# A change to a kernel

A Trainium2 kernel in raw Bass. Each change is traced through the code before it is run; then its result is given, and at the end why.

## The inputs

From the reference program:

~~~python
kernel_name = 'mk_xattn_ffn_d1_seqx_r2_3bbf11'
~~~

The reference program's inputs, by name, type and shape:

~~~text
x: float32 [8, 512, 512]
ctx_1024: float32 [8, 512, 512]
mask_BxS2_bf1: bool [8, 512]
L0_xattn_Wq: float32 [512, 512]
L0_xattn_bq: float32 [512]
L0_xattn_Wk: float32 [512, 512]
L0_xattn_bk: float32 [512]
L0_xattn_Wv: float32 [512, 512]
L0_xattn_bv: float32 [512]
L0_xattn_Wo: float32 [512, 512]
L0_xattn_bo: float32 [512]
L0_ffn_Ws: float32 [512, 8]
L0_ffn_bs: float32 [8]
L0_ffn_W1: float32 [8, 512, 2048]
L0_ffn_b1: float32 [8, 2048]
L0_ffn_W2: float32 [8, 2048, 512]
L0_ffn_b2: float32 [8, 512]
~~~

## The kernel

This version passes the check below. Parts that the changes do not touch are left out, as marked.

~~~python
from contextlib import ExitStack
import concourse.bass as bass
from concourse import mybir
F32 = mybir.dt.float32
F32R = mybir.dt.float32r
BF16 = mybir.dt.bfloat16
F16 = mybir.dt.float16
I32 = mybir.dt.int32
U8 = mybir.dt.uint8
ALU = mybir.AluOpType
ACT = mybir.ActivationFunctionType
AX = mybir.AxisListType
P = 128
QUAD = 32
BANK = 512
MASKED = 2.0 ** 100
class Sem:
    def __init__(self, ctx, nc, name):
        self.sem = ctx.enter_context(nc.semaphore(name))
        self.count = 0
class Queues:
    def __init__(self):
        self.steps = {"pe": [], "act": [], "dve": [], "pool": [], "sp": []}
    def put(self, engine, waits, run, done=None, by=1):
        if done is not None:
            done.count += by
        self.steps[engine].append((list(waits), run, done, by))
        return None if done is None else (done, done.count)
    def emit(self, engine, handle):
        reached = {}
        for waits, run, done, by in self.steps[engine]:
            for sem, value in waits:
                if reached.get(id(sem), 0) < value:
                    handle.wait_ge(sem.sem, value)
                    reached[id(sem)] = value
            last = run(handle)
            if done is not None:
                last.then_inc(done.sem, by)
def attention_moe_kernel(nc, x, ctx_in, mask, Wq, bq, Wk, bk, Wv, bv, Wo, bo,
                         Ws, bs, W1, b1, W2, b2, out, hn_rows, mask_rows):
    B, S, D = x.shape
    SK = ctx_in.shape[1]
    E = Ws.shape[1]
    F = W1.shape[2]
    DH = QUAD
    H = D // DH
    N = B * S
    K = N // E
    DC = D // P
    TB = S // P
    KT = SK // P
    NT = N // P
    HG = P // DH
    GB = H // HG
    NG = B * GB
    SCALE = float(DH) ** -0.5
    EPS = 1e-5
    ROW = hn_rows.shape[1]
    assert S == SK == D == K == BANK and E == 8 and H == 16 and P == 8 * 16
    x_tok = x.rearrange("b s d -> (b s) d")
    ctx_tok = ctx_in.rearrange("b s d -> (b s) d")
    out_tok = out.rearrange("b s d -> (b s) d")
    q = Queues()
    put = q.put
    with ExitStack() as top:
        def sem(name):
            return Sem(top, nc, name)
        def sb(scope, name, shape, dt=F32):
            return scope.enter_context(nc.sbuf_tensor(name, shape, dt))
        NSC = 2
        ps_sc = [top.enter_context(nc.psum_tensor(f"ps_sc{i}", [P, BANK], F32)) for i in range(NSC)]
        ps_att = top.enter_context(nc.psum_tensor("ps_att", [P, BANK], F32))
        ps_den = top.enter_context(nc.psum_tensor("ps_den", [P, BANK], F32))
        ps_gen = [top.enter_context(nc.psum_tensor(f"ps_gen{i}", [P, BANK], F32)) for i in range(4)]
        ident = sb(top, "ident", [P, P])
# ... lines 76 to 78 left out
        put("pool", [], lambda e: e.memset(ident[:, :], 0.0), s_const)
        t_zero = (s_const, s_const.count)
        t_ident = put("pool", [t_zero], lambda e: e.affine_select(
            out=ident[:, :], in_=ident[:, :], compare_op=ALU.not_equal, fill=1.0, base=0,
            pattern=[[-1, P]], channel_multiplier=1), s_const)
        ROW_BANKS = (2, 3)
        gen_free = [[] for _ in range(4)]
        deferred = []
        def flush():
            while deferred:
                deferred.pop(0)()
        gen_turn = [1]
        gen_open = set()
        def take_bank(i=None):
            if i is None:
# ... lines 94 to 97 left out
                flush()
# ... lines 99 to 101 left out
        s_ev_act = sem("s_ev_act")
        s_ev_dve = sem("s_ev_dve")
        def raw(ap):
            return ap.bitcast(F32)
        def three(psum, pairs, e):
            n = len(pairs)
            for i, ((wh, wl), (mh, ml)) in enumerate(pairs):
                e.matmul(psum, lhsT=wh, rhs=mh, start=(i == 0), stop=False)
# ... lines 110 to 118 stand in the diff
            w_lo = {w: sb(p1, f"w{w}_lo", [P, DC, D], F32R) for w in "qkvo"}
            ws_sb = sb(p1, "ws_sb", [P, DC, QUAD])
            bs_b = sb(p1, "bs_b", [P, E])
            bo_b = sb(p1, "bo_b", [P, D])
            ones = sb(p1, "ones", [P, QUAD])
            bias_cols = sb(p1, "bias_cols", [P, 3 * DC])
            half = sb(p1, "half", [P, 1])
            keep_scale = sb(p1, "keep_scale", [P, B])
# ... lines 127 to 134 stand in the diff
            ROW_MASK, ROWS_MAX, ROWS_ALL = 3 * DH, 3 * DH + 1, 3 * DH + 3
            v_sb = sb(p1, "v_sb", [P, KT, D])
            NP_ = 6
            p_ring = [sb(p1, f"p_ring{i}", [P, S]) for i in range(NP_)]
            NX = 3
            x_in = [sb(p1, f"x_in{i}", [P, D]) for i in range(NX)]
            maxes = sb(p1, "maxes", [P, HG * TB])
            nmax = [sb(p1, f"nmax_{k}", [HG * TB, P], F32R) for k in ("hi", "lo")]
# ... lines 143 to 149 stand in the diff
            mv = [sb(p1, f"mv{i}", [P, 2]) for i in range(2)]
            rstd = [sb(p1, f"rstd{i}", [P, 1]) for i in range(2)]
            rt_max = sb(p1, "rt_max", [P, TB])
            rt_sum = sb(p1, "rt_sum", [P, TB])
            ones_b = hnT[0:B, 0, :]
            mask_u8 = hnT[0:B, 1, :].bitcast(U8)
            bias_rows = hnT[0:3 * DC, 2, :]
            mask_neg = rden[0:B, :]
            put("pool", [], lambda e: e.memset(ones[:, :], 1.0), s_const)
            put("pool", [], lambda e: e.memset(half[:, :], -0.5), s_const)
            for i in range(NST):
                put("pool", [(s_const, s_const.count)], lambda e, i=i: e.memset(raw(kst[i][ROW_MASK:P, :, :]), 1.0), s_const)
                put("pool", [(s_const, s_const.count)], lambda e, i=i: e.memset(raw(qst[i][ROW_MASK:P, :, :]), 1.0), s_const)
            t_const = (s_const, s_const.count)
            put("sp", [], lambda e: e.dma_start(ws_sb[:, :, 0:E], Ws.rearrange("(c p) n -> p c n", p=P)), s_bias_in, 16)
            put("sp", [], lambda e: e.dma_start(bs_b[:, :], bs.rearrange("(a n) -> a n", a=1).to_broadcast([P, E])), s_bias_in, 16)
            put("sp", [], lambda e: e.dma_start(bo_b[:, :], bo.rearrange("(a n) -> a n", a=1).to_broadcast([P, D])), s_bias_in, 16)
            for n, v in enumerate((bq, bk, bv)):
                put("sp", [], lambda e, n=n, v=v: e.dma_start(
                    bias_rows[n * DC:(n + 1) * DC, :], v.rearrange("(c p) -> c p", p=P)), s_bias_in, 16)
            put("sp", [], lambda e: e.dma_start(mask_u8, mask), s_bias_in, 16)
            t_bias_in = (s_bias_in, s_bias_in.count)
            t_ws0 = put("pool", [t_const], lambda e: e.memset(ws_sb[:, :, E:QUAD], 0.0), s_const)
            s_mask = sem("s_mask")
            t = put("dve", [t_bias_in], lambda e: e.tensor_scalar(
                mask_neg, mask_u8, 1.0, MASKED, ALU.subtract, ALU.mult), s_mask)
            s_mask_store = sem("s_mask_store")
            t_mask = put("sp", [t], lambda e: e.dma_start(raw(mask_rows), mask_neg), s_mask_store, 16)
            s_w_in = [sem(f"s_w_in{i}") for i in range(NP_)]
            s_w_hi, s_w_lo = sem("s_w_hi"), sem("s_w_lo")
            stage_free = [[] for _ in range(NP_)]
            t_w = {}
            n = 0
            for w, src in (("q", Wq), ("k", Wk), ("v", Wv), ("o", Wo)):
                for c in range(DC):
                    slot, n = n % NP_, n + 1
                    t_in = put("sp", stage_free[slot], lambda e, s=slot, c=c, src=src: e.dma_start(
                        p_ring[s][:, :], src[c * P:(c + 1) * P, :]),
                        s_w_in[slot], 16)
                    t_hi = put("act", [t_in], lambda e, s=slot, c=c, w=w: e.activation(
                        w_hi[w][:, c, :], p_ring[s][:, :], ACT.Copy), s_w_hi)
                    t_lo = put("dve", [t_in, t_hi], lambda e, s=slot, c=c, w=w: e.tensor_tensor(
                        w_lo[w][:, c, :], p_ring[s][:, :], raw(w_hi[w][:, c, :]), ALU.subtract), s_w_lo)
                    stage_free[slot] = [t_hi, t_lo]
                t_w[w] = [t_hi, t_lo]
            mask_any = sb(p1, "mask_any", [B, 1])
            mask_diag = sb(p1, "mask_diag", [B, B])
            s_any = sem("s_any")
            t_ones_b = put("dve", [], lambda e: e.memset(ones_b, SCALE), s_any)
            t_any = put("dve", [t_bias_in], lambda e: e.reduce_max(mask_any[:, :], mask_u8, AX.X), s_any)
            t_any = put("dve", [t_any, t_ident], lambda e: e.tensor_scalar(
                mask_diag[:, :], ident[0:B, 0:B], mask_any[:, 0:1], None, ALU.mult), s_any)
            bank, free = take_bank()
            t = put("pe", free + [t_any, t_ones_b], lambda e, bank=bank: e.matmul(
                ps_gen[bank][:, 0:B], lhsT=ones_b, rhs=mask_diag[:, :], start=True, stop=True), s_gen)
            t_keep = put("dve", [t], lambda e, bank=bank: e.tensor_copy(keep_scale[:, :], ps_gen[bank][:, 0:B]), s_ev_dve)
            gen_free[bank] = [t_keep]
            bank, free = take_bank()
            t = put("pe", free + [t_bias_in, t_ident], lambda e, bank=bank: e.transpose(
                ps_gen[bank][:, 0:3 * DC], bias_rows, ident[0:3 * DC, 0:3 * DC]), s_gen)
            t_bias = put("dve", [t], lambda e, bank=bank: e.tensor_copy(bias_cols[:, :], ps_gen[bank][:, 0:3 * DC]), s_ev_dve)
            gen_free[bank] = [t_bias]
            x_in_free = [[] for _ in range(NX)]
            s_x_in = [sem(f"s_x_in{i}") for i in range(NX)]
            x_turn = [0]
            t_xT_read, t_cT_read = [], []
            s_ln = sem("s_ln")
            s_rs = sem("s_rs")
# ... lines 218 to 234 stand in the diff
                else:
                    t_hi = put("act", [t_full, t_bias] + waits, lambda e: e.activation(
                        dst[0], view, ACT.Identity, bias=bias), s_ev_act)
                def lo():
                    w = [t_full, t_hi, *lo_waits] + waits
                    if bias is None:
                        t_lo = put("dve", w, lambda e: e.tensor_tensor(dst[1], view, raw(dst[0]), ALU.subtract), s_ev_dve)
                    else:
                        t_lo = put("dve", w, lambda e: e.scalar_tensor_tensor(
                            dst[1], view, bias, raw(dst[0]), ALU.add, ALU.subtract), s_ev_dve)
                    gen_free[bank] = [t_hi, t_lo]
                    stored(t_hi, t_lo)
                deferred.append(lo)
            t_tr = {}
            loaded = {}
            def load_tile(kind, b, t):
                slot = x_turn[0] % NX
                x_turn[0] += 1
# ... lines 253 to 260 stand in the diff
                bank, free = take_bank()
                def run(e):
                    for c in range(DC):
                        last = e.transpose(ps_gen[bank][:, c * P:(c + 1) * P], x_in[slot][:, c * P:(c + 1) * P], ident[:, :])
                    return last
                tf = put("pe", free + [tk, t_ident], run, s_gen)
                x_in_free[slot] = [tf]
                view = ps_gen[bank][:, :].rearrange("p (c t) -> p c t", c=DC)
                cols = [d[:, :, t * P:(t + 1) * P] for d in dst]
                old = t_xT_read if kind == "x" else t_cT_read
                store_split(bank, cols, view, None, tf, list(old),
                            lambda t_hi, t_lo: t_tr.setdefault((kind, b), []).extend([t_hi, t_lo]))
            v_free = []
            t_v = {}
            def project_v(b, t):
                bank, free = take_bank()
                cols = slice(t * P, (t + 1) * P)
                tf = put("pe", free + t_tr["c", b] + t_w["v"], lambda e: three(
                    ps_gen[bank][:, :], [((cT[0][:, c, cols], cT[1][:, c, cols]),
                                          (w_hi["v"][:, c, :], w_lo["v"][:, c, :])) for c in range(DC)], e), s_gen)
                t_cT_read[:] = [tf]
                tv = put("act", [tf] + v_free, lambda e: e.activation(v_sb[:, t, :], ps_gen[bank][:, :], ACT.Copy), s_ev_act)
                gen_free[bank] = [tv]
# ... lines 284 to 292 stand in the diff
                k = g % NST
                src = xT if w == "q" else cT
                dst = qst[k] if w == "q" else kst[k]
                cols = slice(c4 * P, (c4 + 1) * P)
                held = {}
                def begin():
                    held["bank"], free = take_bank()
                    gen_open.add(held["bank"])
                    return free
                def finish(tf):
                    bank = held["bank"]
                    gen_open.discard(bank)
# ... lines 305 to 311 stand in the diff
                    for part in ("hi", "lo"):
                        for h in range(HG):
# ... lines 314 to 332 stand in the diff
                    psum = ps_gen[held["bank"]][:, :]
                    def run(e):
                        e.matmul(psum, lhsT=wh, rhs=mh, start=(i == 0), stop=False)
                        e.matmul(psum, lhsT=wh, rhs=ml, start=False, stop=False)
                        return e.matmul(psum, lhsT=wl, rhs=mh, start=False, stop=(i == DC - 1))
                    waits = free + t_tr["x" if w == "q" else "c", b] + t_w[w] if i == 0 else []
                    tf = put("pe", waits, run, s_gen)
                    if i == DC - 1:
                        finish(tf)
                return [lambda i=i: part(i) for i in range(DC)]
            s_max = sem("s_max")
            s_maxrow = [sem(f"s_maxrow{i}") for i in range(NST)]
# ... lines 345 to 347 left out
            def row_max(g, h, t):
                bank, free = take_bank(ROW_BANKS[(h * TB + t) % 2])
                ks, qs = kst[g % NST], qst[g % NST]
                tf = put("pe", free + t_stack["q", g] + t_stack["k", g] + [t_stack["mask", g]], lambda e: e.matmul(
                    ps_gen[bank][:, :], lhsT=qs[0:ROWS_MAX, h, t * P:(t + 1) * P], rhs=ks[0:ROWS_MAX, h, :],
                    start=True, stop=True), s_gen)
                col = h * TB + t
                tm = put("dve", [tf] + maxes_free, lambda e: e.reduce_max(maxes[:, col:col + 1], ps_gen[bank][:, :], AX.X), s_max)
                gen_free[bank] = [tm]
                last_max[0] = (tf, tm)
            def max_rows(g):
                tf, tm = last_max[0]
                bank, free = take_bank()
                tt = put("pe", free + [tm, t_ident], lambda e: e.transpose(
                    ps_gen[bank][0:HG * TB, 0:P], maxes[:, :], ident[:, :]), s_gen)
                maxes_free[:] = [tt]
                view = ps_gen[bank][0:HG * TB, 0:P]
                t_hi = put("act", [tt] + nmax_free, lambda e: e.activation(nmax[0][:, :], view, ACT.Copy, scale=-1.0), s_ev_act)
                def lo():
                    t_lo = put("dve", [tt, t_hi] + nmax_free, lambda e: e.scalar_tensor_tensor(
                        nmax[1][:, :], view, -1.0, raw(nmax[0][:, :]), ALU.mult, ALU.subtract), s_ev_dve)
                    gen_free[bank] = [t_hi, t_lo]
                    sm = s_maxrow[g % NST]
                    for r in range(2):
                        row = ROWS_MAX + r
                        dst = qst[g % NST][row:row + 1, :, :].rearrange("p h (t n) -> p (h t) n", n=P)
                        put("sp", [t_hi, t_lo, tf], lambda e, r=r, dst=dst: e.dma_start(raw(dst), raw(nmax[r][:, :])), sm, 16)
                    nmax_free[:] = [(sm, sm.count)]
                    t_maxrow[g] = (sm, sm.count)
                deferred.append(lo)
            s_st, s_exp, s_av = sem("s_st"), sem("s_exp"), sem("s_av")
            sc_free = [[] for _ in range(NSC)]
            p_free = [[] for _ in range(NP_)]
            p_slot = {}
            sc_turn = [0]
            def scores(g, kt, h):
                ks, qs = kst[g % NST], qst[g % NST]
                k, slot = sc_turn[0] % NSC, sc_turn[0] % NP_
                sc_turn[0] += 1
                ts = put("pe", sc_free[k] + [t_maxrow[g]], lambda e: e.matmul(
                    ps_sc[k][:, :], lhsT=ks[0:ROWS_ALL, h, kt * P:(kt + 1) * P], rhs=qs[0:ROWS_ALL, h, :],
                    start=True, stop=True), s_st)
                if kt == KT - 1:
                    stack_free[g % NST] = [ts]
                b = g // GB
                te = put("act", [ts, t_keep] + p_free[slot], lambda e: e.activation(
                    p_ring[slot][:, :], ps_sc[k][:, :], ACT.Exp, scale=keep_scale[:, b:b + 1]), s_exp)
                sc_free[k] = [te]
                p_slot[g, kt, h] = (slot, te)
            att_free = []
            t_oT = {}
            oT_free = []
            s_nrm, s_oh, s_ol = sem("s_nrm"), sem("s_oh"), sem("s_ol")
            s_rd = sem("s_rd")
            soon = []
            nrm_free = [t_mask, t_bias, t_keep]
            def attend(g, kt, psum):
                b, c4 = divmod(g, GB)
                slots = [p_slot[g, kt, h] for h in range(HG)]
                def run(e):
                    for h in range(HG):
                        w = v_sb[:, kt, (c4 * HG + h) * DH:(c4 * HG + h + 1) * DH] if psum is ps_att else ones[:, :]
                        last = e.matmul(psum[h * DH:(h + 1) * DH, :], lhsT=w, rhs=p_ring[slots[h][0]][:, :],
                                        start=(kt == 0), stop=(kt == KT - 1))
                    return last
                ta = put("pe", [s[1] for s in slots] + [t_v[b], t_const] + (list(att_free) if kt == 0 else []), run, s_av)
                for s in slots:
                    p_free[s[0]] = [ta]
                if psum is ps_att:
                    return
                if kt < KT - 1:
                    return
                if c4 == GB - 1:
                    v_free[:] = [ta]
                tc = put("act", [ta] + nrm_free, lambda e: e.activation(rden[:, :], ps_den[:, :], ACT.Copy), s_nrm)
                ta = put("act", [ta] + nrm_free, lambda e: e.activation(att_n[:, :], ps_att[:, :], ACT.Copy), s_nrm)
                att_free[:] = [ta]
                tr = []
                def quarter(n):
# ... lines 427 to 478 stand in the diff
            def route_tile(b, t):
                n = b * TB + t
                slot, th, tsh = t_hn[n]
                bank, free = take_bank()
                def run(e):
                    for c in range(DC):
                        last = e.transpose(ps_gen[bank][:, c * P:(c + 1) * P], hn[slot][:, c * P:(c + 1) * P], ident[:, :])
                    return last
                tf = put("pe", free + [th], run, s_gen)
                hn_free[slot] = [tf, tsh]
                tc = put("act", [tf] + hnT_free, lambda e: e.activation(
                    hnT[:, :, :], ps_gen[bank][:, :].rearrange("p (c t) -> p c t", c=DC), ACT.Copy), s_ev_act)
                gen_free[bank] = [tc]
                held_hnT[n] = tc
            def logits_tile(b, t):
                n = b * TB + t
                bank, free = take_bank()
                def run(e):
                    for c in range(DC):
                        last = e.matmul(ps_gen[bank][c * QUAD:(c + 1) * QUAD, 0:P], lhsT=ws_sb[:, c, :], rhs=hnT[:, c, :],
                                        start=True, stop=True)
                    return last
                tf = put("pe", free + [held_hnT[n], t_bias_in, t_ws0], run, s_gen)
                lgT = hnT[:, 0, :]
                held_lg[n] = put("act", [tf], lambda e: e.activation(
                    lgT, ps_gen[bank][:, 0:P], ACT.Copy), s_ev_act)
                gen_free[bank] = [held_lg[n]]
            def logits_back(b, t):
                n = b * TB + t
                bank, free = take_bank()
                tf = put("pe", free + [held_lg[n]], lambda e: e.transpose(ps_gen[bank][:, 0:P], hnT[:, 0, :], ident[:, :]), s_gen)
                hnT_free[:] = [tf]
                parts = ps_gen[bank][:, 0:P].rearrange("p (c w) -> p w c", w=QUAD)[:, 0:E, :]
                ts = put("dve", [tf], lambda e: e.reduce_sum(probs[:, n, :], parts, AX.X), s_ev_dve)
                gen_free[bank] = [ts]
                tl = put("dve", [ts], lambda e: e.tensor_tensor(probs[:, n, :], probs[:, n, :], bs_b[:, :], ALU.add), s_lg)
                if t == TB - 1:
                    softmax_rows(b, tl)
            def softmax_rows(b, t):
                v = probs[:, b * TB:(b + 1) * TB, :]
                def wide(a):
                    return a[:, :].rearrange("p (t a) -> p t a", a=1).to_broadcast([P, TB, E])
                t = put("dve", [t], lambda e: e.reduce_max(rt_max[:, :], v, AX.X), s_lg)
                t = put("dve", [t], lambda e: e.tensor_tensor(v, v, wide(rt_max), ALU.subtract), s_lg)
                t = put("act", [t], lambda e: e.activation(v, v, ACT.Exp), s_hnT)
                t = put("dve", [t], lambda e: e.reduce_sum(rt_sum[:, :], v, AX.X), s_lg)
                t = put("dve", [t], lambda e: e.reciprocal(rt_sum[:, :], rt_sum[:, :]), s_lg)
                t = put("dve", [t], lambda e: e.tensor_tensor(v, v, wide(rt_sum), ALU.mult), s_lg)
# ... lines 527 to 596 stand in the diff
                    scores(i, kt, 1)
                    fill()
                    if before[0] >= 0:
                        attend(*before, ps_att)
                    fill()
                    if before[0] >= 0:
                        attend(*before, ps_den)
                    scores(i, kt, 2)
                    fill()
# ... lines 606 to 620 stand in the diff
        idx = sb(gate_stack, "idx", [P, E, K // P], I32)
        HALF = E // 2
        A_N, B_N = QUAD, K // QUAD
        with ExitStack() as p2:
            s_go = sem("s_go")
            pT = sb(p2, "pT", [P, 2 * P])
            expert_of = sb(p2, "expert_of", [P, E])
            same = sb(p2, "same", [P, P], BF16)
# ... lines 629 to 641 left out
            first = sb(p2, "first", [P, 2, NT, E])
# ... lines 643 to 659 left out
            put("pool", [(s_c2, s_c2.count)], lambda e: e.iota(tok[:, :], pattern=[[P, NT]], base=-TOK0, channel_multiplier=1,
                                             allow_small_or_imprecise_dtypes=True), s_c2)
            put("pool", [(s_c2, s_c2.count)], lambda e: e.memset(ones_h[:, :], 1.0), s_c2)
            put("pool", [(s_c2, s_c2.count)], lambda e: e.memset(ones_f[:, :], 1.0), s_c2)
            t = (s_c2, s_c2.count)
            put("pool", [t], lambda e: e.affine_select(out=tri[:, :], in_=ones_h[:, :], compare_op=ALU.is_ge, fill=0.0,
                                                       base=0, pattern=[[1, P]], channel_multiplier=-1), s_c2)
            t_c2 = (s_c2, s_c2.count)
            t = dve(t_part1, lambda e: e.reduce_max(expert_of[:, :], ident[:, :].rearrange("p (t e) -> p e t", e=E), AX.X))
# ... lines 669 to 672 left out
            bank, free = take_bank()
            def run(e):
                for r in range(2):
                    last = e.transpose(ps_gen[bank][:, r * P:(r + 1) * P],
# ... lines 677 to 725 left out
            def count(n):
# ... lines 727 to 733 left out
            for hf in range(2):
                psum = ps_gen[hf]
                def run(e, hf=hf, psum=psum):
                    for n in range(NT):
                        c = slice(n * E + hf * HALF, n * E + (hf + 1) * HALF)
                        last = e.matmul(psum[:, 0:HALF * B_N], lhsT=hot_a[:, c, :].rearrange("p e a -> p (e a)"),
# ... lines 740 to 749 left out
        NF = F // P
        TT = K // P
        with ExitStack() as p3:
# ... lines 753 to 755 left out
            w1s = [[sb(p3, f"w1_{k}{i}", [P, DC, FB], F32R) for k in ("hi", "lo")] for i in range(NS)]
            w2s = [[sb(p3, f"w2_{k}{i}", [P, 2, D], F32R) for k in ("hi", "lo")] for i in range(NS)]
            rows = [sb(p3, f"rows{i}", [P, ROW]) for i in range(2 * TT)]
            hT = [[sb(p3, f"hT_{k}{i}", [P, DC, K], F32R) for k in ("hi", "lo")] for i in range(2)]
            gel = [sb(p3, f"gel{i}", [P, K]) for i in range(2)]
            gel_s = [[sb(p3, f"gel_{k}{i}", [P, K], F32R) for k in ("hi", "lo")] for i in range(2)]
# ... lines 762 to 787 left out
            def load_piece(n):
# ... lines 789 to 792 left out
                ta = put("sp", raw_free[r], lambda e: e.dma_start(w1_raw[r][:, :, :], w1v), s_w1_in[r], 16)
                tb = put("sp", raw_free[r], lambda e: e.dma_start(w2_raw[r][:, :, :], w2v), s_w2_in[r], 16)
                t_in[n] = (ta, tb)
            def split_piece(n):
                r, s = n % NR, n % NS
                got = []
                for k, (rw, sp_) in enumerate(((w1_raw[r], w1s[s]), (w2_raw[r], w2s[s]))):
                    th = put("dve", [t_in[n][k]] + split_free[s][k] + t_part2, lambda e, rw=rw, sp_=sp_: e.tensor_copy(
# ... lines 801 to 808 left out
            def gather(ex):
                for tt in range(TT):
                    slot = (ex % 2) * TT + tt
# ... lines 812 to 815 left out
            def transpose_rows(ex, tt):
                slot = (ex % 2) * TT + tt
                k = tt % 2
                psum = ps_tr[k]
                def run(e):
                    for c in range(DC):
                        last = e.transpose(psum[:, c * P:(c + 1) * P], rows[slot][:, c * P:(c + 1) * P], ident[:, :])
# ... lines 823 to 825 left out
                dst = [d[:, :, tt * P:(tt + 1) * P] for d in hT[ex % 2]]
                th = put("act", [tf] + hT_free[ex % 2], lambda e: e.activation(dst[0], view, ACT.Copy), s_ev_act)
# ... lines 828 to 832 left out
            def up(ex, j):
# ... lines 834 to 847 left out
                th = put("act", [tf, t_b1] + s_gfree[k], lambda e: e.activation(
# ... lines 849 to 853 left out
            def down(ex, j):
# ... lines 855 to 857 left out
                def run(e):
                    for tt in range(TT):
# ... lines 860 to 864 left out
                        last = e.matmul(ps_y[tt], lhsT=gl, rhs=wh, start=False, stop=(j == NF - 1))
# ... lines 866 to 881 left out
            def finish(ex, tf):
# ... lines 883 to 885 left out
                for tt in range(TT):
                    slot = k * TT + tt
# ... lines 888 to 894 left out
                    ta = put("pool", [to] + before, lambda e, tt=tt: e.indirect_dma_start(
# ... lines 896 to 913 left out
            order = [(ex, j) for ex in range(E) for j in range(NF)]
# ... lines 915 to 933 left out
        with nc.Block() as block:
            @block.sync
            def _(e):
                q.emit("sp", e)
            @block.gpsimd
            def _(e):
                q.emit("pool", e)
            @block.scalar
            def _(e):
                q.emit("act", e)
            @block.vector
            def _(e):
                q.emit("dve", e)
            @block.tensor
            def _(e):
# ... lines 949 to 952 left out
def kernel(**inputs):
# ... lines 954 to 958 left out
    for name in _INS:
        a = np.ascontiguousarray(inputs[name])
        arrays[f"in_{name}"] = a
        args.append(nc.dram_tensor(f"in_{name}", a.shape, mybir.dt.from_np(a.dtype), kind="ExternalInput").ap())
# ... lines 963 to 965 left out
    hn_rows = nc.dram_tensor("hn_rows", (b * s, d + e), F32, kind="Internal").ap()
    mask_rows = nc.dram_tensor("mask_rows", inputs['mask_BxS2_bf1'].shape, F32R, kind="Internal").ap()
# ... lines 968 to 970 left out
~~~

## The check

Each version is built for the chip and then run in the instruction-level simulator with its race detector on. The run must end, and the outputs must be finite and agree with the reference within bounds. A version can fail by a data race, a semaphore race, a deadlock, NaN or inf, wrong values, a read of memory that it has not written, or a refusal by the build. The simulator fills memory that was never written with NaN and refuses most reads of bytes that still belong to an earlier tile.

## Change 1, to the kernel above

~~~diff
--- before.py
+++ after.py
@@ -110,9 +110,9 @@
                 e.matmul(psum, lhsT=wh, rhs=ml, start=False, stop=False)
                 last = e.matmul(psum, lhsT=wl, rhs=mh, start=False, stop=(i == n - 1))
             return last
-        s_hn_store = [sem(f"s_hn_store{i}") for i in range(2)]
+        s_hn_store = sem("s_hn_store")
         s_probs_store = sem("s_probs_store")
-        s_x1_store = [sem(f"s_x1_store{i}") for i in range(2)]
+        s_x1_store = sem("s_x1_store")
         t_x1_all, t_hn_all = [], []
         with ExitStack() as p1:
             w_hi = {w: sb(p1, f"w{w}_hi", [P, DC, D], F32R) for w in "qkvo"}
@@ -127,8 +127,7 @@
             NH_ = 1
             xT = [sb(p1, f"xT_{k}", [P, DC, S], F32R) for k in ("hi", "lo")]
             cT = [sb(p1, f"cT_{k}", [P, DC, SK], F32R) for k in ("hi", "lo")]
-            qk = {(w, "hi"): sb(p1, f"{w}T_hi", [P, S], F32R) for w in "qk"}
-            qk["q", "lo"] = qk["k", "lo"] = sb(p1, "qkT_lo", [P, S], F32R)
+            qk = {(w, k): sb(p1, f"{w}T_{k}", [P, S], F32R) for w in "qk" for k in ("hi", "lo")}
             NST = 3
             kst = [sb(p1, f"kst{i}", [P, HG, SK], F32R) for i in range(NST)]
             qst = [sb(p1, f"qst{i}", [P, HG, S], F32R) for i in range(NST)]
@@ -143,7 +142,6 @@
             rden = sb(p1, "rden", [P, S])
             att_n = sb(p1, "att_n", [P, S])
             oT = [sb(p1, f"oT_{k}", [P, GB, S], F32R) for k in ("hi", "lo")]
-            x1 = sb(p1, "x1", [P, D])
             hn = [sb(p1, f"hn{i}", [P, D]) for i in range(NH_)]
             hnT = sb(p1, "hnT", [P, DC, P])
             stat = [sb(p1, f"stat{i}", [P, 6]) for i in range(2)]
@@ -218,17 +216,19 @@
             s_norm = sem("s_norm")
             ln_turn = [0]
             ln_free = [[], []]
-            def layernorm(src, dst, t_src, dst_free):
+            def layernorm(src, dst, t_src, dst_free, then):
                 i = ln_turn[0] % 2
                 ln_turn[0] += 1
                 t = put("dve", t_src + ln_free[i], lambda e: e.bn_stats(stat[i][:, :], src), s_ln)
                 t_mv = put("dve", [t], lambda e: e.bn_aggr(mv[i][:, :], stat[i][:, :]), s_ln)
                 t = put("dve", [t_mv], lambda e: e.tensor_scalar(rstd[i][:, :], mv[i][:, 1:2], EPS, None, ALU.add), s_ln)
                 t = put("pool", [t, t_ws0], lambda e: e.tensor_tensor(rstd[i][:, :], rstd[i][:, :], half[:, :], ALU.pow), s_rs)
-                t = put("dve", [t] + dst_free, lambda e: e.tensor_scalar(
-                    dst, src, mv[i][:, 0:1], rstd[i][:, 0:1], ALU.subtract, ALU.mult), s_norm)
-                ln_free[i] = [t]
-                return t
+                def normalise():
+                    tn = put("dve", [t] + dst_free(), lambda e: e.tensor_scalar(
+                        dst, src, mv[i][:, 0:1], rstd[i][:, 0:1], ALU.subtract, ALU.mult), s_norm)
+                    ln_free[i] = [tn]
+                    then(tn)
+                deferred.append(normalise)
             def store_split(bank, dst, view, bias, t_full, waits, stored, lo_waits=()):
                 if bias is None:
                     t_hi = put("act", [t_full] + waits, lambda e: e.activation(dst[0], view, ACT.Copy), s_ev_act)
@@ -253,8 +253,10 @@
                 src = (x_tok if kind == "x" else ctx_tok)[(b * TB + t) * P:(b * TB + t + 1) * P, :]
                 tk = put("sp", x_in_free[slot], lambda e: e.dma_start(x_in[slot][:, :], src), s_x_in[slot], 16)
                 if kind == "x":
-                    tk = layernorm(x_in[slot][:, :], x_in[slot][:, :], [tk], [])
-                loaded[kind, b, t] = (slot, tk)
+                    layernorm(x_in[slot][:, :], x_in[slot][:, :], [tk], lambda: [],
+                              lambda tn: loaded.update({(kind, b, t): (slot, tn)}))
+                else:
+                    loaded[kind, b, t] = (slot, tk)
             def transpose_tile(kind, b, t):
                 slot, tk = loaded[kind, b, t]
                 dst = xT if kind == "x" else cT
@@ -284,9 +286,10 @@
                 t_v[b] = tv
             s_stack = [{w: sem(f"s_stack_{w}{i}") for w in "qk"} for i in range(NST)]
             s_mask_row = [sem(f"s_mask_row{i}") for i in range(NST)]
+            mask_of, t_mask_row = [None] * NST, [None] * NST
             stack_free = [[] for _ in range(NST)]
             t_stack = {}
-            qk_free = {"q": [], "k": [], "lo": []}
+            qk_free = {(w, k): [] for w in "qk" for k in ("hi", "lo")}
             s_stack_lo = [{w: sem(f"s_stack_lo_{w}{i}") for w in "qk"} for i in range(NST)]
             def project_qk(w, g):
                 b, c4 = divmod(g, GB)
@@ -305,7 +308,7 @@
                     (t_xT_read if w == "q" else t_cT_read)[:] = [tf]
                     n = ("q", "k").index(w) * DC + c4
                     store_split(bank, [qk[w, "hi"][:, :], qk[w, "lo"][:, :]], ps_gen[bank][:, :],
-                                bias_cols[:, n:n + 1], tf, qk_free[w], stack, qk_free["lo"])
+                                bias_cols[:, n:n + 1], tf, qk_free[w, "hi"], stack, qk_free[w, "lo"])
                 def stack(*parts):
                     order = ("hi", "lo", "hi") if w == "q" else ("hi", "hi", "lo")
                     sems = {"hi": s_stack[k][w], "lo": s_stack_lo[k][w]}
@@ -314,19 +317,20 @@
                             for r in range(3):
                                 if order[r] != part:
                                     continue
-                                put("pool" if w == "k" else "sp", [parts[("hi", "lo").index(part)], t_const] + stack_free[k],
+                                put("sp", [parts[("hi", "lo").index(part)], t_const] + stack_free[k],
                                     lambda e, h=h, r=r, part=part: e.dma_start(
                                         raw(dst[r * DH:(r + 1) * DH, h, :]), raw(qk[w, part][h * DH:(h + 1) * DH, :])), sems[part], 16)
                     t_hi_out, t_lo_out = [(sm, sm.count) for sm in sems.values()]
-                    qk_free[w], qk_free["lo"] = [t_hi_out], [t_lo_out]
+                    qk_free[w, "hi"], qk_free[w, "lo"] = [t_hi_out], [t_lo_out]
+                    if w == "k" and mask_of[k] != b:
+                        mask_of[k] = b
+                        src_m = raw(mask_rows[b:b + 1, :]).rearrange("p (a n) -> p a n", a=1).to_broadcast([1, HG, SK])
+                        t_mask_row[k] = put("sp", [t_mask, t_const] + stack_free[k], lambda e: e.dma_start(
+                            raw(kst[k][ROW_MASK:ROW_MASK + 1, :, :]), src_m), s_mask_row[k], 16)
                     if w == "k":
-                        src_m = raw(mask_rows[b:b + 1, :]).rearrange("p (a n) -> p a n", a=1).to_broadcast([1, HG, SK])
-                        t_stack["mask", g] = put("sp", [t_mask], lambda e: e.dma_start(
-                            raw(kst[k][ROW_MASK:ROW_MASK + 1, :, :]), src_m), s_mask_row[k], 16)
+                        t_stack["mask", g] = t_mask_row[k]
                     t_stack[w, g] = [t_hi_out, t_lo_out]
                 def part(i):
-                    if i == 0:
-                        flush()
                     free = begin() if i == 0 else []
                     wh, wl = w_hi[w][:, i, cols], w_lo[w][:, i, cols]
                     mh, ml = src[0][:, i, :], src[1][:, i, :]
@@ -427,52 +431,56 @@
                     c = slice(n * P, (n + 1) * P)
                     t = put("dve", [tc], lambda e: e.reciprocal(rden[:, c], rden[:, c]), s_rd)
                     tr[:] = [t]
+                def divide():
+                    tr[:] = [put("dve", [ta] + tr, lambda e: e.tensor_tensor(att_n[:, :], att_n[:, :], rden[:, :], ALU.mult), s_rd)]
                 def split_output():
-                    tn = put("dve", [ta] + tr, lambda e: e.tensor_tensor(att_n[:, :], att_n[:, :], rden[:, :], ALU.mult), s_rd)
+                    tn = tr[0]
                     bias = bias_cols[:, 2 * DC + c4:2 * DC + c4 + 1]
-                    th = put("act", [tn, t_bias] + oT_free, lambda e: e.activation(
+                    free = list(oT_free)
+                    th = put("act", [tn, t_bias] + free, lambda e: e.activation(
                         oT[0][:, c4, :], att_n[:, :], ACT.Identity, bias=bias), s_oh)
-                    free = list(oT_free)
                     def lo():
                         tl = put("dve", [tn, th] + free, lambda e: e.scalar_tensor_tensor(
                             oT[1][:, c4, :], att_n[:, :], bias, raw(oT[0][:, c4, :]), ALU.add, ALU.subtract), s_ol)
                         nrm_free[:] = [th, tl]
                         t_oT[b] = [th, tl]
                     deferred.append(lo)
-                soon.extend([lambda n=n: quarter(n) for n in range(S // P)] + [split_output])
+                soon.extend([lambda n=n: quarter(n) for n in range(S // P)] + [divide, split_output])
             s_x1 = sem("s_x1")
-            x1_free = []
             hn_free = [[] for _ in range(NH_)]
             t_hn = {}
+            residual = {}
+            def load_residual(b, t):
+                rows = slice((b * TB + t) * P, (b * TB + t + 1) * P)
+                xs = x_turn[0] % NX
+                x_turn[0] += 1
+                tr = put("sp", x_in_free[xs], lambda e: e.dma_start(x_in[xs][:, :], x_tok[rows, :]), s_x_in[xs], 16)
+                tr = put("pool", [tr, t_bias_in], lambda e: e.tensor_tensor(x_in[xs][:, :], x_in[xs][:, :], bo_b[:, :], ALU.add), s_x1)
+                residual[b, t] = (xs, tr)
             def output_tile(b, t):
                 while soon:
                     soon.pop(0)()
                 flush()
                 n = b * TB + t
                 rows = slice(n * P, (n + 1) * P)
-                xs = x_turn[0] % NX
-                x_turn[0] += 1
-                xres = x_in[xs]
-                tr = put("sp", x_in_free[xs], lambda e: e.dma_start(xres[:, :], x_tok[rows, :]), s_x_in[xs], 16)
-                tr = put("pool", [tr, t_bias_in], lambda e: e.tensor_tensor(xres[:, :], xres[:, :], bo_b[:, :], ALU.add), s_x1)
+                xs, tr = residual[b, t]
+                x1 = x_in[xs]
                 bank, free = take_bank()
                 cols = slice(t * P, (t + 1) * P)
                 tf = put("pe", free + t_oT[b] + t_w["o"], lambda e: three(
                     ps_gen[bank][:, :], [((oT[0][:, c, cols], oT[1][:, c, cols]),
                                           (w_hi["o"][:, c, :], w_lo["o"][:, c, :])) for c in range(GB)], e), s_gen)
                 oT_free[:] = [tf]
-                t1 = put("dve", [tf, tr] + x1_free, lambda e: e.tensor_tensor(
-                    x1[:, :], ps_gen[bank][:, :], xres[:, :], ALU.add), s_ev_dve)
+                t1 = put("dve", [tf, tr], lambda e: e.tensor_tensor(
+                    x1[:, :], ps_gen[bank][:, :], x1[:, :], ALU.add), s_ev_dve)
                 gen_free[bank] = [t1]
-                x_in_free[xs] = [t1]
-                sm = s_x1_store[0]
-                ts = put("sp", [t1], lambda e: e.dma_start(out_tok[rows, :], x1[:, :]), sm, 16)
+                ts = put("sp", [t1], lambda e: e.dma_start(out_tok[rows, :], x1[:, :]), s_x1_store, 16)
                 slot = n % NH_
-                th = layernorm(x1[:, :], hn[slot][:, :], [t1], hn_free[slot])
-                x1_free[:] = [ts, th]
-                sh = s_hn_store[slot]
-                tsh = put("sp", [th], lambda e: e.dma_start(hn_rows[rows, 0:D], hn[slot][:, :]), sh, 16)
-                t_hn[n] = (slot, th, tsh)
+                def store_row(th):
+                    x_in_free[xs] = [ts, th]
+                    tsh = put("sp", [th], lambda e: e.dma_start(hn_rows[rows, 0:D], hn[slot][:, :]), s_hn_store, 16)
+                    t_hn[n] = (slot, th, tsh)
+                layernorm(x1[:, :], hn[slot][:, :], [t1], lambda: hn_free[slot], store_row)
             s_hnT, s_lg = sem("s_hnT"), sem("s_lg")
             hnT_free, held_lg = [], {}
             held_hnT = {}
@@ -527,70 +535,61 @@
                 rows = hn_rows[b * S:(b + 1) * S, D:D + E].rearrange("(t p) e -> p t e", p=P)
                 put("sp", [t], lambda e: e.dma_start(rows, v), s_probs_store, 16)
                 return t
-            def prepare(b):
-                order = [("c", t) for t in range(TB)] + [("x", t) for t in range(TB)]
-                todo = list(order)
-                for _ in range(2):
-                    load_tile(todo[0][0], b, todo.pop(0)[1])
-                items = []
-                for k, t in order:
-                    def item(k=k, t=t):
-                        if todo:
-                            load_tile(todo[0][0], b, todo.pop(0)[1])
-                        transpose_tile(k, b, t)
-                    items.append(item)
-                return items
-            T_PART, T_TILE, T_TRANSPOSE, T_ROW = 0.65, 2.6, 0.45, 0.45
-            def merge(*lists):
-                n = [(a + (b - a) * (k + 0.5) / len(items), i, k)
-                     for i, (items, a, b) in enumerate(lists) for k in range(len(items))]
-                return [lists[i][0][k] for _, i, k in sorted(n)]
+            GAPS = 5 * KT
+            def spread_over(a, b, items):
+                return [(a + (b - a) * (k + 0.5) / len(items), item) for k, item in enumerate(items)]
+            def prepare(kind, b):
+                return ([lambda t=t: load_tile(kind, b, t) for t in range(TB)],
+                        [lambda t=t: transpose_tile(kind, b, t) for t in range(TB)])
             def maxes_of(g):
-                if not 0 <= g < NG:
-                    return []
-                return [(T_ROW, lambda h=h, t=t: row_max(g, h, t)) for h in range(HG) for t in range(TB)]
-            def projections(g):
-                if g >= NG:
-                    return []
-                first = [(T_TRANSPOSE, f) for f in prepare(g // GB)] if g % GB == 0 else []
-                return first + [(T_PART, f) for f in project_qk("k", g) + project_qk("q", g)]
-            def late(b):
-                outs = [(T_TILE, lambda t=t: output_tile(b, t)) for t in range(TB)]
-                tr, lg, bk = ([(0.4, lambda t=t, f=f: f(b, t)) for t in range(TB)] for f in (route_tile, logits_tile, logits_back))
-                return [outs[0], outs[1]][:1] + [x for t in range(TB) for x in
-                        ([tr[t]] + ([outs[t + 1]] if t + 1 < TB else []) + [lg[t], bk[t]])]
+                return [lambda h=h, t=t: row_max(g, h, t) for h in range(HG) for t in range(TB)]
             def around(i):
-                lists = [(projections(i + 2), 0.0, 0.6)]
-                if i >= GB and i % GB == 0:
-                    lists.append((late(i // GB - 1), 0.4, 1.0))
-                lists.append((maxes_of(i + 1), 0.2, 0.85))
-                last = [(0.1, lambda: max_rows(i + 1))] if i + 1 < NG else []
-                lists.append((last, 0.87, 0.93))
-                return merge(*lists)
-            for _, item in projections(0) + projections(1) + maxes_of(0) + [(0, lambda: max_rows(0))]:
-                item()
+                r, places = i % GB, []
+                if i + 1 < NG:
+                    places += spread_over(0.0, 0.74, maxes_of(i + 1)) + [(0.8, lambda: max_rows(i + 1))]
+                if i + 2 < NG:
+                    k_at, q_at = {0: ((0.0, 0.13), (0.3, 0.45)), 2: ((0.03, 0.2), (0.4, 0.6))}.get(r, ((0.03, 0.22), (0.23, 0.42)))
+                    places += spread_over(*k_at, project_qk("k", i + 2)) + spread_over(*q_at, project_qk("q", i + 2))
+                b = i // GB
+                if r == 0:
+                    places += spread_over(0.13, 0.28, [lambda t=t: project_v(b, t) for t in range(KT)])
+                if r == 1 and b + 1 < B:
+                    loads, trs = prepare("c", b + 1)
+                    places += spread_over(0.5, 0.9, loads) + spread_over(0.76, 1.0, trs)
+                if r == 2 and b + 1 < B:
+                    loads, trs = prepare("x", b + 1)
+                    places += spread_over(0.0, 0.26, loads) + spread_over(0.2, 0.4, trs)
+                if b > 0:
+                    for t in range(TB):
+                        at = 0.5 + 0.13 * t
+                        steps = [(at - 0.2, load_residual), (at, output_tile), (at + 0.15, route_tile),
+                                 (at + 0.21, logits_tile), (at + 0.27, logits_back)]
+                        places += [(x - r, lambda f=f, t=t: f(b - 1, t)) for x, f in steps if 0 <= x - r < 1 and r < 2]
+                return sorted(places, key=lambda p: p[0])
+            for kind in "cx":
+                loads, trs = prepare(kind, 0)
+                for f in loads[:2]:
+                    f()
+                for n, f in enumerate(trs):
+                    flush()
+                    f()
+                    if n + 2 < TB:
+                        loads[n + 2]()
+            for f in project_qk("k", 0) + project_qk("q", 0) + project_qk("k", 1) + project_qk("q", 1) + maxes_of(0):
+                f()
             flush()
-            GAPS = 5 * KT
+            max_rows(0)
+            flush()
             for i in range(NG):
                 items = around(i)
-                total = sum(c for c, _ in items)
-                gap, spent = [0], [0.0]
+                gap = [0]
                 def fill():
                     gap[0] += 1
-                    if gap[0] == GAPS:
-                        flush()
+                    flush()
                     if soon:
                         soon.pop(0)()
-                    while items and spent[0] < total * gap[0] / GAPS:
-                        cost, item = items.pop(0)
-                        spent[0] += cost
-                        item()
-                    while gap[0] == GAPS and items:
+                    while items and items[0][0] < gap[0] / GAPS:
                         items.pop(0)[1]()
-                    if gap[0] == GAPS:
-                        flush()
-                    if i % GB == 0 and 3 <= gap[0] < 3 + KT:
-                        project_v(i // GB, gap[0] - 3)
                 for kt in range(KT):
                     before = (i, kt - 1) if kt else (i - 1, KT - 1)
                     scores(i, kt, 0)
@@ -606,15 +605,23 @@
                     scores(i, kt, 3)
                     fill()
                     fill()
+                flush()
             attend(NG - 1, KT - 1, ps_att)
             attend(NG - 1, KT - 1, ps_den)
             while soon:
                 soon.pop(0)()
-            for _, item in late(B - 1):
-                item()
+            flush()
+            load_residual(B - 1, 0)
+            for t in range(TB):
+                if t + 1 < TB:
+                    load_residual(B - 1, t + 1)
+                output_tile(B - 1, t)
+                flush()
+                for f in (route_tile, logits_tile, logits_back):
+                    f(B - 1, t)
             t_probs = (s_lg, s_lg.count)
-            t_x1_all = [(s, s.count) for s in s_x1_store]
-            t_hn_all = [(s, s.count) for s in s_hn_store + [s_probs_store]]
+            t_x1_all = [(s_x1_store, s_x1_store.count)]
+            t_hn_all = [(s, s.count) for s in (s_hn_store, s_probs_store)]
             t_part1 = [(s, s.count) for s in (s_gen, s_st, s_av, s_ev_act, s_ev_dve, s_exp, s_oh, s_ol, s_nrm, s_rd,
                                               s_norm, s_hnT, s_lg, s_x1)] + t_x1_all + t_hn_all
         gate_stack = top
~~~

### Trace

1. Inventory, in diff order.
- `s_hn_store`, `s_x1_store`: from two-element lists to one semaphore each.
- `qk`: separate lo buffers for q and k (+2 KiB). `x1` is removed (-2 KiB), so SBUF space is unchanged.
- `layernorm`: the final normalise moves into `deferred`, with `dst_free()` read at that time and a `then` callback.
- `load_tile`: `loaded` for x is set by the callback.
- `mask_of`, `t_mask_row`: mask row loaded only when a slot's batch changes. `qk_free` is keyed by (w, part).
- k stacking moves from pool to sp, and `flush()` in `part` is gone.
- `divide` is split off, and `split_output` reads `tr[0]`.
- `load_residual` is new. `x1` is now `x_in[xs]`, and `store_row` sets `x_in_free` and `t_hn`.
- The schedule becomes positions in 0..1 over `GAPS` = 20. The fill loop and tail are rewritten, and `t_x1_all`/`t_hn_all` follow the single semaphores.

2. Sizes. K = N/8 = 512 gives N = 4096, B = 8, TB = KT = 4, GB = 4, NG = 32. Five `fill()` calls per kt give gaps 1..20.

3. Mask row. Could a kst slot keep a stale mask? Slot 0 takes g = 0, 3 (b = 0), then g = 6 (b = 1, reloaded after `stack_free`). Stack DMAs write rows 0..95 only and the mask sits in row 96, so g = 3 still finds the row of batch 0. `t_stack["mask", g] = t_mask_row[k]` keeps the wait.

4. `qk` lo buffers. Each part's next writer waits `qk_free[w, part]`. The act write gets the hi token through `waits` and the dve write adds the lo token. The callback `stack` replaces both before the same w comes round again, since every `fill()` flushes. Closed.

5. Is `project_v` late for its first reader? Its positions are 0.149, 0.186, 0.224, 0.261. The last is below 6/20, so it is issued at gap 6, the first fill of kt = 1, and `attend(i, 0, ps_att)` comes after that fill. `v_free` is set by the ps_den attend after gap 2, ahead of the first projection at gap 3. The order holds.

6. x and c tiles. c loads sit at 0.55, 0.65, 0.75, 0.85 and the transposes at 0.79, 0.85, 0.91, 0.97. The fourth load reuses the slot freed by the 0.79 transpose. x loads sit at 0.0325, 0.0975, 0.1625, 0.2275 and the first transpose at 0.225, again ahead of the reuse. Deferred `loaded` entries exist by then.

7. oT. `soon` holds four quarters, `divide` and `split_output`. They begin draining at gap 3 and finish by gap 8, and `lo` is flushed at gap 9. `output_tile` for t = 0 is at 0.5, popped at gap 11 because the test is strict. `t_oT` is present. `divide` carries `[ta] + tr`, covering the att_n copy and the reciprocals.

8. New normalise against `hn`. `NH_ = 1`, so every tile writes `hn[0]`. The free list is set only in `route_tile`: `hn_free[slot] = [tf, tsh]`. The deferred call reads `lambda: hn_free[slot]` when it is flushed. Is `route_tile(t)` put before the flush of tile t+1's normalise? Positions for i = 4 (r = 0, b-1 = 0):
- output: 0.50, 0.63, 0.76, 0.89
- route: 0.65, 0.78, 0.91, 1.04 (the last in the next group)

`fill()` does `gap[0] += 1`, then `flush()`, then pops items with position `< gap/20`.

9. Tiles 2 and 3 by hand. `output_tile(0, 3)` at 0.89 < 0.90 is popped at gap 18 and appends its normalise to `deferred`. `route_tile(0, 2)` at 0.91 is not below 0.90, so it waits for gap 19. Gap 19 begins with `flush()`, which puts tile 3's normalise on dve. At that moment `hn_free[0]` is what `route_tile(0, 1)` left: `[tf1, tsh1]`. Only afterwards does gap 19 pop `route_tile(0, 2)`.

10. What waits does the tile 3 write of `hn[0]` then carry? The rstd token `t` from pool, plus tf1 and tsh1. Two readers of tile 2 are outstanding:
- the sp DMA `hn_rows[rows, 0:D] <- hn[slot]` (tsh2), which waits only `[th]`;
- the PE transposes of route 2, which wait `free + [th2]`.

Nothing makes the dve write wait for tsh2 or for route 2. The DMA runs asynchronously after th2. dve reaches tile 3 through `[tf, tr]` of its output matmuls and its statistics, none of which follow the completion of tsh2. An earlier flush inside `take_bank` could only move the normalise earlier still. The overwrite is unordered with the DMA read, and the PE transposes, put later, may read tile 3's rows as tile 2's.

11. Tiles 0 and 1. Output 1 at 0.63 goes at gap 13. Route 0 at 0.65 against 13/20 = 0.65 is not strictly less, so it goes at gap 14, after that gap's flush. `hn_free[0]` is still the initial `[]`, so tile 1's normalise waits for neither tsh0 nor the transpose of tile 0. Tiles 1 and 2 are in order: 0.76 and 0.78 both fall below 0.80, so route 1 is put in gap 16 before gap 17's flush. The removed code's `late` put `tr[t]` before `outs[t + 1]`, which is the order now lost.

12. `s_x1_store`. In i = 4, x_turn starts at 16, so residuals take slots 1, 2, 0, 1. Residual 3 (0.69, gap 14) waits `(s_x1_store, 16)` from tile 0, while tile 1's store was already put at gap 13 and nothing makes it wait for tile 0's store. The Trainium skill's DMA page states that two DMAs in flight on one semaphore can satisfy such a wait with the later one's engine increments. This may be a second fault, of the semaphore kind.

13. `s_hn_store` has the same exposure once step 11 lets two hn stores overlap. The tail loop calls `route_tile` straight after each `output_tile` and flush, so `hn` is ordered there.

14. Weighing. The hn overwrite at i = 4 is fixed by the put order and is there on every schedule: tile 1's dve write is unordered with the transposes of tile 0, and later tile 3's write with the DMA read of tile 2. It is put at gap 14's flush, before residual 3's wait in the same gap. The shared-semaphore wait is a close second, and wrong routing values would follow behind. The forecast is a data race on `hn[0]`.

Verdict before the run: it fails with a data race (chance of passing: 4 in 100).

### Result

The version failed with a data race.

~~~text
RaceCondition: Single-core race (core 0)
WRITE(hn0) without proper synchronization with prior op READ(hn0) which is PE instruction #674, but this WRITE is only synchronized with PE instructions through #672.
Prior Instruction I-10287 :  PE Matmult wait:S[s_norm]>=9 out=[dt.float32@ps_gen1_set:[[512, 128], [1, 128]]] in=[dt.float32@ident_set:[[128, 128], [1, 128]], dt.float32@hn0_set:[[512, 128], [1, 128]]] start_tensor_calc=True stop_tensor_calc=True is_transpose=True tile_size=(128, 128) tile_position=(0, 0) 
Current Instruction I-5420 : DVE TensorScalarPtr wait:S[s_rs]>=10 out=[dt.float32@hn0_set:[[512, 128], [1, 512]]] in=[dt.float32@x_in2_set:[[512, 128], [1, 512]], dt.float32@mv1_set:[[2, 128], [1, 1]], dt.float32@rstd1_set:[[1, 128], [1, 1]]] op0=AluOpType.subtract reverse0=False op1=AluOpType.mult reverse1=False apply_transpose=False is_tensor_scalar_addr=False is_scalar_tensor_tensor=False is_tensor_tensor_scan=False negate_second_output=False  update:S[s_norm]++1
~~~

## Trying a fix

Step 11 found this: the write (s_rs>=10, `x_in2`, `mv1`) is tile 1's normalise, and PE read #674 (s_norm>=9) is tile 0's transpose, against synchronisation only through #672. Outputs spaced 0.16 restore the order; step 12's shared x1 semaphore gets one per `x_in` slot.

~~~diff
--- before.py
+++ after.py
@@ -113,5 +113,5 @@
         s_hn_store = sem("s_hn_store")
         s_probs_store = sem("s_probs_store")
-        s_x1_store = sem("s_x1_store")
+        s_x1_store = [sem(f"s_x1_store{i}") for i in range(3)]
         t_x1_all, t_hn_all = [], []
         with ExitStack() as p1:
@@ -475,5 +475,5 @@
                     x1[:, :], ps_gen[bank][:, :], x1[:, :], ALU.add), s_ev_dve)
                 gen_free[bank] = [t1]
-                ts = put("sp", [t1], lambda e: e.dma_start(out_tok[rows, :], x1[:, :]), s_x1_store, 16)
+                ts = put("sp", [t1], lambda e: e.dma_start(out_tok[rows, :], x1[:, :]), s_x1_store[xs], 16)
                 slot = n % NH_
                 def store_row(th):
@@ -562,5 +562,5 @@
                 if b > 0:
                     for t in range(TB):
-                        at = 0.5 + 0.13 * t
+                        at = 0.5 + 0.16 * t
                         steps = [(at - 0.2, load_residual), (at, output_tile), (at + 0.15, route_tile),
                                  (at + 0.21, logits_tile), (at + 0.27, logits_back)]
@@ -621,5 +621,5 @@
                     f(B - 1, t)
             t_probs = (s_lg, s_lg.count)
-            t_x1_all = [(s_x1_store, s_x1_store.count)]
+            t_x1_all = [(s, s.count) for s in s_x1_store]
             t_hn_all = [(s, s.count) for s in (s_hn_store, s_probs_store)]
             t_part1 = [(s, s.count) for s in (s_gen, s_st, s_av, s_ev_act, s_ev_dve, s_exp, s_oh, s_ol, s_nrm, s_rd,
~~~

Routes at 0.65, 0.81 and 0.97 now precede outputs at 0.66, 0.82 and 0.98, so each later normalise reads the finished `hn_free`. `logits_back` at +0.27 still precedes the next route at +0.31, keeping `hnT` ordered. The serial `hn` stores make `s_hn_store` safe, and a slot's reload orders its next x1 store. No SBUF is added, only two semaphores. The risk left is the unprinted part of `take_bank` and faults after group 4. Chance of passing: 86 in 100.

The patched version passed the check.

The run confirms the two edits together; neither was run alone, and the patched version was not run on a chip. The patch cures the overwrite by put order. It gives up the single `s_x1_store` and the 0.13 spacing, so route 3 moves to 0.13 of the next group. The order still rests on positions: `lambda: hn_free[slot]` would again read a stale list if the offsets moved. That is the place to harden.

## Why change 1 failed

A wait list orders a write only after the readers registered when the list is read. With `NH_ = 1` that means `route_tile(t)` before tile t+1's normalise is put, as the earlier `late` order had it. The Trainium skill's overview states that unsynchronised concurrent access to the same memory is a real hazard, so a chip could transpose tile 1's rows as tile 0's (not run).

The trace in hindsight. The forecast was right, and step 11 decided it. The message names the PE transpose, as step 14 does. Step 9's tiles 3 and 2 stay likely, not run.

Step 12's `s_x1_store` wait was not run by itself. Before the change, `x1_free` held `ts`, so each store was issued only after the earlier one had completed. The patched version gives each `x_in` slot its own semaphore, and the slot's reload waits for its store.

Step 13 goes too far for `s_hn_store` under step 11's order. The normalise waits that are put there name only `tsh1` and `tsh3`, whose counts include the overlapping `tsh0` and `tsh2`, and the next store is issued after each wait. Only a flush by `take_bank` in gap 16 would put a wait for `tsh0` beside the uncounted `tsh1`. In the patched version each normalise of tiles 1 to 3 waits for the previous tile's `tsh`, so the single semaphore is enough there.

Two side remarks rest on the `flush()` inside `take_bank`. Step 4's reason, "every `fill()` flushes", leaves out the opening `project_qk` calls, which have no `fill()` between k of group 0 and k of group 1; only the `flush()` inside `take_bank` can run there. Step 11's "Tiles 1 and 2 are in order" holds only if no `take_bank` flushes between `output_tile(0, 2)` and the end of `route_tile(0, 1)` in gap 16.

To carry over. When a write to a reused buffer is deferred and takes its free list at flush time, place the flush against the call that registers the readers of the buffer's previous contents, gap by gap and with the exact strict comparison.
